# A change to a kernel

A Trainium2 kernel in raw Bass. Each change is traced through the code before it is run; then its result is given, and at the end why.

## The inputs

From the reference program:

~~~python
kernel_name = 'mk_prb_d1_jaxref_r8_cb12b9'
~~~

The reference program's inputs, by name, type and shape:

~~~text
L0_attn_x: float32 [2, 1024, 128]
L0_attn_wq: float32 [128, 1024]
L0_attn_wk_down: float32 [128, 64]
L0_attn_wv_down: float32 [128, 64]
L0_attn_wk_up: float32 [32, 128]
L0_attn_wv_up: float32 [32, 128]
L0_attn_wo: float32 [1024, 128]
L0_ffn_Wqkv: float32 [6, 128, 3072]
L0_ffn_q_scale: float32 [6, 64]
L0_ffn_k_scale: float32 [6, 64]
L0_ffn_Wo: float32 [6, 1024, 128]
L0_ffn_ln_g: float32 [6, 128]
L0_ffn_ln_b: float32 [6, 128]
L0_ffn_W1: float32 [6, 128, 682]
L0_ffn_b1: float32 [6, 682]
L0_ffn_W2: float32 [6, 341, 128]
L0_ffn_b2: float32 [6, 128]
~~~

## The kernel

This version passes the check below. Parts that the changes do not touch are left out, as marked.

~~~python
from contextlib import ExitStack
import numpy as np
import concourse.bass as bass
from concourse import mybir
F32 = mybir.dt.float32
F32R = mybir.dt.float32r
BF16 = mybir.dt.bfloat16
ALU = mybir.AluOpType
ACT = mybir.ActivationFunctionType
AXX = mybir.AxisListType.X
AXXY = mybir.AxisListType.XY
P = 128
B, T, D = 2, 1024, 128
NT = T // P
TILES = B * NT
GH, KV, GD, LAT = 8, 2, 128, 32
REP = GH // KV
G_SCALE = float(GD) ** -0.5
DEPTH, LH, LD, WIN = 6, 16, 64, 32
HALF = LD // 2
HD = LH * LD
NP = LH // 2
NW = P // WIN
QK_SCALE = 8.0
FF = int(D * 4 * 2 / 3)
FJ = [(0, 128), (128, 128), (256, FF - 256)]
CH = 512
NC = B * T // CH
NEG = -1.0e30
C_SH, C_ID, C_LAST, C_CAUS, C_1, C_MASK = 0, 1, 128, 160, 288, 289
C_N = C_MASK + 2 * 64
# ... lines 32 to 37 stand in the diff
STEPS = DEPTH * TILES + 11
NSTEP = B * KV * (NT // 2) * REP
# ... lines 40 to 46 stand in the diff
    c[:, C_ID:C_ID + P] = np.eye(P)
    c[:, C_1] = 1.0
# ... lines 49 to 51 left out
    first = inside & ((i[:, None] >= WIN) | (k >= WIN))
# ... lines 53 to 61 left out
    scale = np.power(base[None, :], power[:, None])
    cos, sin = np.cos(freqs), np.sin(freqs)
    eight = f(QK_SCALE)
    tabs = [cos / scale, cos / scale, -sin / scale, sin / scale,
            eight * cos * scale, eight * cos * scale, -sin * scale * eight, sin * scale * eight]
    tabs = np.concatenate(tabs, axis=1).astype(f).reshape(NT, P, 4 * LD).transpose(1, 0, 2)
    return c, np.ascontiguousarray(tabs)
def build(nc, x, wqT, wkd4, wvd, wkuT, wvuT, wo, wqk, wvo, w1, w2, par, sca, cst_d, tab_d, out):
    ctx = ExitStack()
    with ctx:
        def sb(name, shape, dtype=F32):
            return ctx.enter_context(nc.sbuf_tensor(name, shape, dtype))
        def sem(name):
            return ctx.enter_context(nc.semaphore(name))
        cst = sb("cst", [P, C_N])
# ... lines 77 to 83 stand in the diff
        qkraw = sb("qkraw", [P, 2, HD])
        w1w = sb("w1w", [P, B * T], F32R)
        W1H, W1L = w1w[:, 0:2 * FF], w1w[:, 2 * FF:4 * FF]
        W1 = sb("W1", [P, 2 * FF])
        W2 = sb("W2", [P, 2, 3, D])
# ... lines 89 to 99 stand in the diff
        ident = cst[:, C_ID:C_ID + P]
        caus = cst[:, C_CAUS:C_CAUS + P]
# ... lines 102 to 105 left out
        small = sb("small", [P, 512])
# ... lines 107 to 109 left out
        rs = small[:, 64:64 + 7 * 33].rearrange("p (k n) -> p k n", k=7)
        rin = small[:, 370:436].rearrange("p (i n) -> p i n", i=2)
        nmax = small[:, 328:344]
        den = small[:, 344:360]
        st6 = small[:, 360:366]
# ... lines 115 to 133 stand in the diff
        gptL = [arena[:, o:o + REP * NT * P].rearrange("p (h k t) -> p h k t", h=REP, k=NT) for o in (0, 13056)]
        gptS = [arena[:, o:o + REP * NT // 2 * P].rearrange("p (h k t) -> p h k t", h=REP, k=NT // 2) for o in (6144, 11008)]
        X = arena[:, 4096:6144].rearrange("p (b t) -> p b t", b=B)
# ... lines 137 to 151 left out
        def bk(i):
            return banks[:, 512 * i:512 * i + 512]
        def two(i):
            return banks[:, 512 * i:512 * i + 1024]
        def halves(i):
            return two(i).rearrange("p (o k t) -> p k o t", o=2, k=NP)
        s = {}
        for n in ("gw_mm ln_xT wvo_mm gL_mm gS_mm gA_mm gB_mm gC_mm gK_mm gQ_mm gV_mm gX_mm gy_mm go_mm "
                  "gw_cp x_init wvo_cp gK_up gQ_up graw va_cp gL_exp gS_exp gA_cp grc_cp "
                  "st_bn st_ag st_eps ln_x0 rs_0 ln_mr gK_lo gQ_lo gL_max gS_max gB_cp gC_cp grec gy_n g_add "
# ... lines 162 to 177 stand in the diff
        def after(eng, name, n):
            if n > 0:
                eng.wait_ge(s[name], n)
# ... lines 181 to 183 left out
        def is_tile(G):
            return 0 <= G <= LAST_TILE
        def chunk_at(G, lag):
            c = (G - lag) // 4
            return c if (G - lag) % 4 == 0 and 0 <= c < DEPTH * NC else None
# ... lines 189 to 191 left out
        def columns(c):
            b, t0 = divmod(c % NC * CH, T)
# ... lines 194 to 217 left out
        for it in range(B * KV - 1):
# ... lines 219 to 233 left out
        def _(sp):
# ... lines 235 to 270 left out
            def place_queries(it, z):
# ... lines 272 to 277 left out
                for h in range(REP):
                    for o, part in ((0, stH), (1, stL), (2, stH), (3, stL)):
                        sp.dma_start(gQ[h][LAT * o:LAT * (o + 1), CH * z:CH * (z + 1)].bitcast(F32), part[LAT * h:LAT * (h + 1), :].bitcast(F32))\
                          .then_inc(gQ_in[h], 16)
# ... lines 282 to 288 stand in the diff
            load_w2(1)
            load_par(0)
            load_par(1)
            sp.wait_ge(s["wk_L"], 1)
            sp.wait_ge(s["wq_L"], 1)
            sp.dma_start(WVO0, wvo[0]).then_inc(wvo_in, 16)
# ... lines 295 to 301 stand in the diff
                    sp.wait_ge(s["wk_L"], l + 1)
                    sp.wait_ge(s["wq_L"], l + 1)
# ... lines 304 to 312 left out
                if n == 3 and l + 1 < DEPTH:
                    sp.wait_ge(s["tab"], 8 * l + 8)
                    load_scales(l + 1)
                if n == 10 and 0 < l and l + 1 < DEPTH:
                    sp.wait_ge(s["f_mm"], NC * l)
                    load_w2(l + 1)
# ... lines 319 to 325 stand in the diff
            sp.wait_ge(out_in, 16 * NC)
        @block.gpsimd
        def _(pool):
            pool.memset(xs[:, :, 0:1], 0.0).then_inc(s["zeroed"], 1)
            pool.memset(zrow[:, :], 0.0).then_inc(s["zeroed"], 1)
            def rounded(w, wH, name):
# ... lines 332 to 340 stand in the diff
                pool.tensor_tensor(xsL[:, b, t0:t0 + CH], xs[:, b, t0:t0 + CH], xsH[:, b, t0:t0 + CH], ALU.subtract)\
                    .then_inc(s["xs_L"], 1)
# ... lines 343 to 349 left out
            def shifted(c):
                b, t0 = divmod(c * CH, T)
                pool.wait_ge(s["x_init"], c + 1)
                x = columns(c)
                pool.tensor_copy(xs[0:64, b, t0:t0 + CH], x[0:64, :]).then_inc(s["xs"], 1)
                pool.wait_ge(s["zeroed"], 2)
                pool.wait_ge(s["xs"], 2 * c + 1)
                pool.tensor_copy(xs[64:128, b, t0 + 1:t0 + 1 + CH], x[64:128, :]).then_inc(s["xs"], 1)
                pool.wait_ge(s["xs"], 2 * c + 2)
            def upper_first(c):
                b, t0 = divmod(c * CH, T)
                pool.wait_ge(s["xs"], 2 * c + 2)
                rounded(xs[:, b, t0:t0 + CH], xsH[:, b, t0:t0 + CH], "xs_H")
            def lower_weights(l, z, nameH, nameL):
                pool.wait_ge(s[nameH], l + 1)
                pool.tensor_tensor(qkL[:, z, :], qkraw[:, z, :], qkH[:, z, :], ALU.subtract).then_inc(s[nameL], 1)
# ... lines 366 to 368 left out
            for z, (upper, lower) in enumerate((("wk_H", "wk_L"), ("wq_H", "wq_L"))):
                rounded(qkraw[:, z, :], qkH[:, z, :], upper)
                lower_weights(0, z, upper, lower)
# ... lines 372 to 378 stand in the diff
                pool.wait_ge(s["gK_lo"], 2 * it + z + 1)
            def split_queries(it, z):
# ... lines 381 to 385 left out
                pool.tensor_tensor(stL, raw[1], stH, ALU.subtract).then_inc(s["gQ_lo"], 1)
# ... lines 387 to 393 left out
            for c in range(2):
# ... lines 395 to 401 stand in the diff
            def over(a, k):
                return a.rearrange("p (h o) -> p h o", o=1).to_broadcast([P, LH, k])
# ... lines 404 to 415 left out
            def scale_probs(k):
                if is_tile(k):
# ... lines 418 to 420 left out
                    pool.tensor_tensor(p, p, d, ALU.mult).then_inc(s["p_nrm"], 1)
            def rotate_keys(k):
                if is_tile(k):
                    pool.wait_ge(s["k_s"], k + 1)
                    pool.tensor_tensor(kc, kc, ks, ALU.add).then_inc(s["k_add"], 1)
            def rotate_queries(k):
# ... lines 427 to 446 stand in the diff
                        pool.wait_ge(s["k_ss"], k + 1)
                        pool.wait_ge(s["q_ss"], k + 1)
                    after(pool, "ln_eps", k - 3)
                    after(pool, "rk", k)
                    pool.tensor_scalar(rs[:, 0, :], rin[:, k % 2, :], 1e-24, None, ALU.max).then_inc(s["r_cl"], 1)
                    pool.wait_ge(s["r_cl"], k + 1)
                    pool.tensor_scalar(rs[:, 1, :].bitcast(mybir.dt.int32), rs[:, 0, :].bitcast(mybir.dt.int32), -0.5,
                                       float(0x5F3759DF), ALU.mult, ALU.add).then_inc(s["r_y0"], 1)
# ... lines 455 to 464 left out
                    pool.tensor_tensor(rs[:, 4, :], rs[:, 1, :], rs[:, 6, :], ALU.mult).then_inc(s["rk"], 1)
# ... lines 466 to 469 left out
                    pool.tensor_tensor(heads(kc), heads(kc), over(rs[:, 4, 0:LH], LD), ALU.mult).then_inc(s["k_nrm"], 1)
# ... lines 471 to 474 left out
                    pool.tensor_tensor(heads(qc), heads(qc), over(rs[:, 4, LH:2 * LH], LD), ALU.mult).then_inc(s["q_nrm"], 1)
# ... lines 476 to 486 left out
            def shifted_lower(c):
                if c is not None and c < (DEPTH - 1) * NC:
                    lower_shifted(c + NC)
# ... lines 490 to 499 stand in the diff
                next_key_weights(G)
# ... lines 501 to 506 left out
        def _(act):
# ... lines 508 to 510 left out
            def columns_in(g4, bank):
                b, t0 = divmod(4 * g4, NT)
                act.activation(X[:, b, P * t0:P * (t0 + 4)], bk(bank), ACT.Copy).then_inc(s["x_init"], 1)
# ... lines 514 to 516 left out
            def unit_out(unit):
                kind, n, z = unit
                bank = bank_of(unit)
# ... lines 520 to 526 stand in the diff
                if kind == "Q":
                    act.wait_ge(s["gQ_mm"], 2 * n + z + 1)
                    if n == 0:
                        for h in range(REP * z):
                            act.wait_ge(gQ_in[h], 64)
                        act.activation(stH, bk(bank), ACT.Copy).then_inc(s["gQ_up"], 1)
# ... lines 533 to 545 left out
            def shifted(c, x):
                b, t0 = divmod((c % NC) * CH, T)
# ... lines 548 to 614 left out
            def square_queries(k):
                if is_tile(k):
                    act.wait_ge(s["q_mm"], k + 1)
                    after(act, "q_ss", k)
                    act.activation(sqq, two(0), ACT.Square).then_inc(s["q_sq"], 1)
            def next_query_upper(k):
                if is_tile(k) and k % TILES == TILES - 1 and k < LAST_TILE:
                    act.wait_ge(s["q_mm"], k + 1)
                    upper_weights(k // TILES + 1, 1, "wq_H")
# ... lines 624 to 632 stand in the diff
                    after(act, "s_mm", k)
                    act.activation(qT.rearrange("p k (o t) -> p k o t", o=2), halves(2), ACT.Copy).then_inc(s["qT_cp"], 1)
            def copy_probs(k):
                if is_tile(k):
                    act.wait_ge(s["pt_mm"], k + 1)
                    after(act, "o_mm", k)
# ... lines 639 to 646 stand in the diff
            def copy_values_upper(k):
                if is_tile(k):
                    copy_values(k, 1)
            def mask_scores(k):
                if is_tile(k):
                    mask = masks[0 if tile_at(k)[1] == 0 else 1].rearrange("p (e k) -> p e k", e=1).to_broadcast([P, LH, 64])
                    act.wait_ge(s["v_cp0"], k + 1)
                    act.wait_ge(s["v_cp1"], k + 1)
# ... lines 655 to 661 stand in the diff
                    folded_upper(k // TILES + 1, 0)
            def next_folded_upper(k):
                if is_tile(k) and k % TILES == TILES - 1 and k < LAST_TILE:
                    folded_upper(k // TILES + 1, 1)
            def exponentials(k):
                if is_tile(k):
                    act.wait_ge(s["s_sub"], k + 1)
                    act.activation(prob[:, k % 2, :], prob[:, k % 2, :], ACT.Exp).then_inc(s["s_exp"], 1)
            def copy_layer(c):
                if c is not None and c < (DEPTH - 1) * NC:
                    act.wait_ge(s["xT_mm"], c + 1)
                    shifted(c + NC, bk(XT_BANK))
            def copy_columns(k):
# ... lines 675 to 684 stand in the diff
                    after(act, "rk", k)
                    act.activation(rs[:, 5, :], rs[:, 3, :], ACT.Ln).then_inc(s["y_ln"], 1)
                    act.wait_ge(s["y_ln"], k + 1)
                    act.activation(rs[:, 6, :], rs[:, 5, :], ACT.Exp, scale=-0.5).then_inc(s["y_exp"], 1)
                    if k == LAST_TILE + 4:
                        act.preload_act_table_set("gelu_and_others")
            def gelu(c, j):
                if c is not None:
                    m = FJ[j][1]
# ... lines 694 to 702 stand in the diff
                act.wait_ge(par_in[l % 2], 16 * (l // 2) + 16)
                for j in range(3):
                    after(act, f"a_mm{j}", NC * l)
                act.activation(W1H[:, :], W1[:, :], ACT.Copy, scale=parv[:, l % 2, V_G:V_G + 1]).then_inc(s["w1_H"], 1)
# ... lines 707 to 713 left out
            act.wait_ge(s["ones"], 2)
            for G in range(STEPS):
                next_key_upper(G)
# ... lines 717 to 723 stand in the diff
                copy_keys(G - 1)
# ... lines 725 to 729 left out
                next_folded_lower(G - 1)
                mask_scores(G - 1)
# ... lines 732 to 740 stand in the diff
                x, h, y, q = (w[:, k, 0:n] for k in range(4))
                dve.tensor_scalar(h, x, -0.5, None, ALU.mult).then_inc(s[name], 1)
                dve.tensor_scalar(y.bitcast(mybir.dt.int32), x.bitcast(mybir.dt.int32), -0.5, float(0x5F3759DF),
                                  ALU.mult, ALU.add).then_inc(s[name], 1)
                for k in range(3):
                    dve.wait_ge(s[name], count + 3 * k + 2)
                    dve.tensor_tensor(q, y, y, ALU.mult).then_inc(s[name], 1)
# ... lines 748 to 752 left out
            def moments_of(b):
# ... lines 754 to 761 left out
                dve.tensor_scalar(rs[:, 0, NT * b:NT * (b + 1)], gag[:, NT * b:NT * (b + 1), 1], 1e-5, None, ALU.add).then_inc(s["st_eps"], 1)
                dve.wait_ge(s["st_eps"], b + 1)
# ... lines 764 to 770 stand in the diff
                dve.wait_ge(s["gQ_up"], 2 * it + z + 1)
                dve.tensor_tensor(stL, bk(bank), stH, ALU.subtract).then_inc(s["gQ_lo"], 1)
# ... lines 773 to 827 left out
                    peak_short(t + 1)
            reciprocals(PAIRS - 1)
            scale_outputs(PAIRS - 2)
            add_outputs(PAIRS - 2)
            dve.memset(gl[2][64:128, :], 1.0).then_inc(s["ones"], 1)
            dve.memset(rin[:, :, :], 1.0).then_inc(s["ones"], 1)
            dve.wait_ge(s["ones"], 2)
            def heads(a):
                return a.rearrange("p (h k) -> p h k", h=LH)
            def swapped(a):
                return a.rearrange("p (h z k) -> p h z k", h=LH, z=2)[:, :, ::-1, :]
# ... lines 839 to 887 left out
            def maxima(k):
                if is_tile(k):
                    dve.wait_ge(s["s_mm"], k + 1)
                    dve.reduce_max(nmax[:, :], two(4).rearrange("p (h k) -> p h k", h=LH), AXX).then_inc(s["s_max"], 1)
            def subtract(k):
                if is_tile(k):
                    after(dve, "pt_mm", k - 1)
                    dve.wait_ge(s["s_max"], k + 1)
                    dve.tensor_tensor(prob[:, k % 2, :].rearrange("p (z h c) -> p z h c", z=2, h=LH),
# ... lines 897 to 911 stand in the diff
                    dve.wait_ge(s["ln_ag"], k + 1)
                    dve.wait_ge(s["r_cl"], k + 3)
                    dve.tensor_scalar(rin[:, k % 2, 32:33], ag[:, k % 2, 1:2], 1e-5, None, ALU.add).then_inc(s["ln_eps"], 1)
            def w1_lower(l):
                dve.wait_ge(s["w1_H"], l + 1)
                dve.scalar_tensor_tensor(W1L[:, :], W1[:, :], parv[:, l % 2, V_G:V_G + 1], W1H[:, :], ALU.mult,
                                         ALU.subtract).then_inc(s["w1_L"], 1)
            def gated(c, j):
                if c is not None:
                    m = FJ[j][1]
# ... lines 922 to 928 stand in the diff
                    biases(c // NC + 1)
# ... lines 930 to 940 left out
            cosine_keys(0)
# ... lines 942 to 962 stand in the diff
                next_w1_lower(ahead_at(G, 13))
# ... lines 964 to 969 left out
        def _(pe):
            def mm(o, l, r, start=True, stop=True):
                return pe.matmul(o, l, r, start=start, stop=stop)
            pe.wait_ge(lat_wq, 32)
            for kv in range(KV):
                for h in range(REP):
                    ins = mm(bk(6)[:, P * kv + LAT * h:P * kv + LAT * (h + 1)], gwqT[:, kv * REP + h, :], gwku)
            ins.then_inc(s["gw_mm"], 1)
            pe.wait_ge(c_in, 16)
            def input_columns(g4, bank):
                for k in range(4):
                    ins = pe.transpose(bk(bank)[:, P * k:P * k + P], Xt[:, 4 * g4 + k, :], ident)
# ... lines 982 to 985 left out
            def unit_in(unit):
# ... lines 987 to 999 left out
                if kind == "V":
                    pe.wait_ge(lat_w, 48)
                    pe.wait_ge(s["x_init"], 2 * n + 2)
                    for t in range(NT):
                        ins = mm(o[:, 2 * LAT * t:2 * LAT * (t + 1)], X[:, n, P * t:P * (t + 1)], gwv)
# ... lines 1005 to 1010 left out
            freed = {}
# ... lines 1012 to 1014 left out
            def products(l, r):
# ... lines 1016 to 1018 left out
                for q in range(4):
                    for o in range(2):
# ... lines 1021 to 1027 stand in the diff
                for j in range(3):
                    after(pe, f"gl{j}", NC * l)
                    after(pe, f"h{j}", NC * l)
                claim(7)
                for k in range(6):
                    j0, m = FJ[k % 3]
                    at = j0 + FF * (k // 3)
                    ins = mm(bk(7)[0:m, k:k + 1], W1[:, at:at + m], parv[:, l % 2, V_B:V_B + 1])
                ins.then_inc(s["b1_mm"], 1)
                freed[7] = ("b1", l + 1)
            def projected(k, z):
                b, i = tile_at(k)
                xH, xL = xsH[:, b, P * i:P * (i + 1)], xsL[:, b, P * i:P * (i + 1)]
                claim(0, 1)
                for h in range(2):
# ... lines 1043 to 1045 left out
                    ins = mm(bk(h), xL, qkH[:, z, c0:c1], False, True)
                return ins
            def project_keys(k):
                if is_tile(k):
                    pe.wait_ge(s["xs_L"], k // 4 + 1)
                    pe.wait_ge(s["wk_L"], k // TILES + 1)
                    projected(k, 0).then_inc(s["k_mm"], 1)
                    freed[0] = freed[1] = ("k_s", k + 1)
            def score_row(o, it, h, i):
                n = (i + 1) * P
# ... lines 1056 to 1062 stand in the diff
                if t == 0:
                    pe.wait_ge(s["x_init"], 2)
                if t == 0:
                    pe.wait_ge(s["gmask"], 2)
                if p == 0 and h == 0:
                    pe.wait_ge(s["gK_lo"], 2 * it + 2)
# ... lines 1069 to 1076 left out
            def turn(unit, src, nb):
                o = bk(bank_of(unit))
                pe.wait_ge(s[vacated(unit)[0]], vacated(unit)[1])
                for k in range(nb):
                    ins = pe.transpose(o[:, P * k:P * (k + 1)], src[:, P * k:P * (k + 1)], ident)
# ... lines 1082 to 1166 left out
            def transposes(src):
                claim(2, 3)
                for k in range(NP):
                    for o in range(2):
                        r = slice(64 * o, 64 * o + 64)
                        ins = pe.transpose(bk(2 + o)[:, 64 * k:64 * (k + 1)], src[r, P * k:P * (k + 1)], ident[r, r])
# ... lines 1173 to 1183 left out
            def transpose_queries(k):
                if is_tile(k):
                    pe.wait_ge(s["q_nrm"], k + 1)
                    transposes(qc).then_inc(s["qT_mm"], 1)
                    freed[2] = freed[3] = ("qT_cp", k + 1)
            def transpose_probs(k):
                if is_tile(k):
# ... lines 1191 to 1220 stand in the diff
                if is_tile(k):
                    values(k, 0)
            def values_upper(k):
                if is_tile(k):
                    values(k, 1)
# ... lines 1226 to 1233 stand in the diff
                        for m in range(NQ):
                            for w in range(NW):
                                ins = pe.matmul(bk(PV_BANK)[WIN * w:WIN * (w + 1), 0:D], ptile[:, NQ * z + m, WIN * w:WIN * (w + 1)],
                                                block_of(k, w - 1 + z)[:, D * m:D * (m + 1)],
                                                start=(z, m) == (0, 0), stop=(z, m) == (1, NQ - 1), skip_group_check=True)
                    ins.then_inc(s["o_mm"], 1)
# ... lines 1240 to 1246 left out
            def ln_columns(k):
                if is_tile(k):
# ... lines 1249 to 1272 stand in the diff
                    for j in range(3):
                        pe.wait_ge(s[f"h{j}"], c + 1)
                    claim(DN_BANK)
                    for t in range(4):
                        for j in range(3):
                            m = FJ[j][1] + (j == 2)
                            ins = mm(bk(DN_BANK)[:, P * t:P * (t + 1)], gl[j][0:m, P * t:P * (t + 1)], W2[0:m, c // NC % 2, j, :], j == 0, j == 2)
# ... lines 1280 to 1284 left out
            def layer_columns(c):
                if c is not None and c < (DEPTH - 1) * NC:
                    pe.wait_ge(s["x_new"], c + 1)
                    claim(XT_BANK)
                    for k in range(4):
                        ins = pe.transpose(bk(XT_BANK)[:, P * k:P * (k + 1)], Xt[:, c % NC * 4 + k, :], ident)
                    ins.then_inc(s["xT_mm"], 1)
                    freed[XT_BANK] = ("xs", 2 * (c + NC) + 2)
            for G in range(STEPS):
# ... lines 1294 to 1304 left out
                up_value(chunk_at(G, 12), 1)
                next_products_lower(G - 2)
# ... lines 1307 to 1317 stand in the diff
_OUT = ("out_0_dram", (B, T, D))
def kernel(L0_attn_x, L0_attn_wq, L0_attn_wk_down, L0_attn_wv_down, L0_attn_wk_up, L0_attn_wv_up, L0_attn_wo,
# ... lines 1320 to 1338 left out
    cst, tabs = shape_constants()
    ins = {
        "x": a(L0_attn_x),
        "wqT": a(L0_attn_wq).T,
        "wkd4": np.broadcast_to(a(L0_attn_wk_down).reshape(D, KV, 1, LAT), (D, KV, 4, LAT)).reshape(D, KV, 4 * LAT),
        "wvd": a(L0_attn_wv_down),
        "wkuT": a(L0_attn_wk_up).T,
# ... lines 1346 to 1366 left out
~~~

## The check

Each version is built for the chip and then run in the instruction-level simulator with its race detector on. The run must end, and the outputs must be finite and agree with the reference within bounds. A version can fail by a data race, a semaphore race, a deadlock, NaN or inf, wrong values, a read of memory that it has not written, or a refusal by the build. The simulator fills memory that was never written with NaN and refuses most reads of bytes that still belong to an earlier tile.

## Change 1, to the kernel above

~~~diff
--- before.py
+++ after.py
@@ -32,6 +32,7 @@
 (V_G, V_B, V_B1A, V_B1G) = 0, 1, 2, 5
 V_N = 8
 RV = 6
+KB = 6
 NQ = 4
 STEPS_OF_LAYER = TILES
 LAST_TILE = DEPTH * TILES - 1
@@ -40,7 +41,8 @@
 PAIRS = B * KV * (NT // 2)
 PAIRS_OF_BATCH = KV * (NT // 2)
 PV_BANK, V_BANK, XT_BANK, DN_BANK = 6, 4, 7, 7
-LAST_GELUS = (1, 2,)
+GATE_BANK, VALUE_BANK = (6, 7, 7), (6, 7, 6)
+LAST_GELU = 2
 def shape_constants():
     c = np.zeros((P, C_N), np.float32)
     i = np.arange(P)
@@ -77,7 +79,6 @@
         parv = sb("parv", [P, 2, V_N])
         b1p = sb("b1p", [P, 6])
         sca_s = sb("sca_s", [P, 4 * LD])
-        tabc = sb("tabc", [P, NT, 4 * LD])
         tabs = sb("tabs", [P, NT, 4 * LD])
         qkH = sb("qkH", [P, 2, HD], F32R)
         qkL = sb("qkL", [P, 2, HD], F32R)
@@ -89,11 +90,14 @@
         xsH = sb("xsH", [P, B, T + 1], F32R)
         xsL = sb("xsL", [P, B, T + 1], F32R)
         xs = sb("xs", [P, B, T + 1])
-        xnw = sb("xnw", [P, 4 * CH], F32R)
-        xnH, xnL = (xnw[:, 2 * CH * i:2 * CH * (i + 1)].rearrange("p (f n) -> p f n", f=2) for i in range(2))
-        M = sb("M", [P, NQ, NQ, D])
+        xnw = sb("xnw", [P, 3 * CH], F32R)
+        quarters = [xnw[:, CH * i:CH * (i + 1)] for i in range(3)] + [w1w[:, 4 * FF:4 * FF + CH]]
+        xnH, xnL = quarters[0:2], quarters[2:4]
+        MH = sb("MH", [P, NQ, NQ, D], F32R)
         gq2 = sb("gq2", [P, 2, T], F32R)
-        gK = [xnw[:, T * z:T * (z + 1)] for z in range(2)]
+        ML = gq2.rearrange("p z t -> p (z t)").rearrange("p (q m n) -> p q m n", q=NQ, m=NQ)
+        vst = sb("vst", [P, 2, 2 * CH])
+        gK = [quarters[0:2], quarters[2:4]]
         gQ = [xsH[:, 1, 0:T], xsL[:, 1, 0:T], gq2[:, 0, :], gq2[:, 1, :]]
         stH, stL = (w1w[:, CH * z:CH * (z + 1)] for z in range(2))
         identR, causR = (w1w[:, 2 * CH + P * z:2 * CH + P * (z + 1)] for z in range(2))
@@ -115,19 +119,19 @@
         ag = small[:, 366:370].rearrange("p (i n) -> p i n", i=2)
         g6 = small[:, 370:466].rearrange("p (t k) -> p t k", k=6)
         gag = small[:, 466:498].rearrange("p (t k) -> p t k", k=2)
+        nmr = small[:, 498:500]
         lns = sb("lns", [P, 2, D])
         lnx = sb("lnx", [P, D])
         zrow = sb("zrow", [1, D // 2])
-        xnf = sb("xnf", [P, D])
-        arena = sb("arena", [P, 19200])
-        kT = arena[:, 0:1280].rearrange("p (k t) -> p k t", k=NP)
-        qT = arena[:, 1280:2304].rearrange("p (k t) -> p k t", k=NP)
-        kc, ks, qc, qs = (arena[:, 2304 + HD * i:2304 + HD * (i + 1)] for i in range(4))
-        sqk, sqq = (arena[:, 6400 + HD * i:6400 + HD * (i + 1)] for i in range(2))
-        ptile = arena[:, 8448:9472].rearrange("p (k t) -> p k t", k=NP)
-        gl = [arena[:, 9472 + CH * j:9472 + CH * (j + 1)] for j in range(3)]
-        vw = arena[:, 11008:11008 + RV * HD].rearrange("p (s n) -> p s n", s=RV)
-        WVO = arena[:, 17152:19200].rearrange("p (z k n) -> p z k n", z=2, k=NP)
+        arena = sb("arena", [P, 19456])
+        kT = arena[:, 0:NP * KB * WIN].rearrange("p (k t) -> p k t", k=NP)
+        qT = arena[:, 1536:2560].rearrange("p (k t) -> p k t", k=NP)
+        kc, ks, qc, qs = (arena[:, 2560 + HD * i:2560 + HD * (i + 1)] for i in range(4))
+        sqk, sqq = (arena[:, 6656 + HD * i:6656 + HD * (i + 1)] for i in range(2))
+        ptile = arena[:, 8704:9728].rearrange("p (k t) -> p k t", k=NP)
+        gl = [arena[:, 9728 + CH * j:9728 + CH * (j + 1)] for j in range(3)]
+        vw = arena[:, 11264:11264 + RV * HD].rearrange("p (s n) -> p s n", s=RV)
+        WVO = arena[:, 17408:19456].rearrange("p (z k n) -> p z k n", z=2, k=NP)
         def block_of(k, b):
             n = NW * k + b
             return vw[:, n // 2 % RV, 512 * (n % 2):512 * (n % 2 + 1)]
@@ -162,16 +166,17 @@
                   "zeroed gmask ln_x1").split():
             s[n] = sem(n)
         for n in ("k_mm q_mm kT_mm qT_mm s_mm pt_mm o_mm lnB_mm g_mm0 g_mm1 g_mm2 a_mm0 a_mm1 a_mm2 f_mm M_mm b1_mm v_mm0 v_mm1 xT_mm "
-                  "k_sq q_sq kT_cp qT_cp s_exp pt_cp xn_cp xn_H y_sq y_ln y_exp gl0 gl1 gl2 xs xs_H wk_H wq_H w1_H M_H v_cp0 v_cp1 s_msk "
+                  "k_sq q_sq kT_cp qT_cp s_exp pt_cp xn_H y_sq y_ln y_exp gl0 gl1 gl2 xs xs_H wk_H wq_H w1_H M_H M_L v_cp0 v_cp1 s_msk "
                   "s_sum s_inv k_c k_s k_ss q_c q_s q_ss r_cl r_y0 r_q r_r s_max s_sub ln_x ln_bn ln_ag ln_eps "
                   "x1 h0 h1 h2 x_new b1 fin_add ones "
-                  "p_nrm k_add q_add look rk k_nrm q_nrm xn_L tab xs_L wk_L wq_L w1_L pads vw_0").split():
+                  "p_nrm k_add q_add look rk k_nrm q_nrm row_mr xn_L tab xs_L wk_L wq_L w1_L pads vw_0").split():
             s[n] = sem(n)
         c_in, qk_in, wvo_in, w1_in, sca_in, tab_in = (
             sem(n) for n in ("c_in", "qk_in", "wvo_in", "w1_in", "sca_in", "tab_in"))
         w2_in = [sem("w2_in0"), sem("w2_in1")]
         par_in = [sem("par_in0"), sem("par_in1")]
         rows_in = [sem("rows_in0"), sem("rows_in1")]
+        v_in = [sem("v_in0"), sem("v_in1")]
         lat_w, lat_wq, lat_k, out_in = (sem(n) for n in ("lat_w", "lat_wq", "lat_k", "out_in"))
         gQ_in = [sem(f"gQ_in{h}") for h in range(REP)]
         xl_in = [sem(f"xl_in{i}") for i in range(4)]
@@ -282,7 +287,7 @@
             place_queries(0, 0)
             load_qk(0)
             load_scales(0)
-            sp.dma_start(tabc[:, :, :], tab_d).then_inc(tab_in, 16)
+            sp.dma_start(tabs[:, 0:NT // 2, :], tab_d[:, 0:NT // 2, :]).then_inc(tab_in, 16)
             place_queries(0, 1)
             load_w1(0)
             load_w2(0)
@@ -295,7 +300,27 @@
             for it in range(1, B * KV):
                 for z in range(2):
                     place_queries(it, z)
+            sp.wait_ge(s["gK_lo"], 2 * B * KV)
+            sp.wait_ge(s["gQ_lo"], 2 * B * KV)
+            sp.dma_start(tabs[:, NT // 2:NT, :], tab_d[:, NT // 2:NT, :]).then_inc(tab_in, 16)
+            def load_table(k):
+                l, n = divmod(k, TILES)
+                if 0 <= k <= LAST_TILE and n >= NT and l + 1 < DEPTH:
+                    sp.wait_ge(s["q_s"], k + 1)
+                    sp.wait_ge(s["tab"], NT * (l + 1) + n - NT)
+                    sp.dma_start(tabs[:, n - NT, :], tab_d[:, n - NT, :]).then_inc(tab_in, 16)
+            def place_values(k, g):
+                if k <= LAST_TILE:
+                    sp.wait_ge(s[f"v_cp{g}"], k + 1)
+                    after(sp, "o_mm", k - 1)
+                    for q in range(2 * g, 2 * g + 2):
+                        for w in range(NW):
+                            sp.dma_start(block_of(k, w)[WIN * q:WIN * (q + 1), :], vst[WIN * w:WIN * (w + 1), g, CH * (q % 2):CH * (q % 2 + 1)])\
+                              .then_inc(v_in[g], 16)
             out_t = out.rearrange("b (t p) d -> p (b t) d", p=P)
+            for k in range(2):
+                for g in range(2):
+                    place_values(k, g)
             for k in range(LAST_TILE + 1):
                 l, n = divmod(k, TILES)
                 if n == 2 and l + 1 < DEPTH:
@@ -319,7 +344,10 @@
                 if n == 12 and l > 0 and l + 1 < DEPTH:
                     sp.wait_ge(s["x_new"], NC * l)
                     load_par(l + 1)
+                place_values(k + 2, 0)
                 rows_in_place(k)
+                place_values(k + 2, 1)
+                load_table(k + 3)
             for c in range(NC):
                 sp.wait_ge(s["fin_add"], c + 1)
                 sp.dma_start(out_t[:, 4 * c:4 * c + 4, :], res[:, 4 * c:4 * c + 4, :]).then_inc(out_in, 16)
@@ -332,9 +360,9 @@
                 one = cst[:, C_1:C_1 + 1].to_broadcast([P, w.shape[-1]])
                 pool.tensor_tensor(wH, w, one, ALU.mult).then_inc(s[name], 1)
             def scale_table(l, n, count):
-                pool.wait_ge(tab_in, 16)
+                pool.wait_ge(tab_in, 16 * (1 + n // (NT // 2)) if l == 0 else 32 + 16 * (NT * (l - 1) + n + 1))
                 pool.wait_ge(sca_in, 16 * l + 16)
-                pool.tensor_tensor(tabs[:, n, :], tabc[:, n, :], sca_s[:, :], ALU.mult).then_inc(s["tab"], 1)
+                pool.tensor_tensor(tabs[:, n, :], tabs[:, n, :], sca_s[:, :], ALU.mult).then_inc(s["tab"], 1)
             def lower_shifted(c):
                 b, t0 = divmod((c % NC) * CH, T)
                 pool.wait_ge(s["xs_H"], c + 1)
@@ -372,7 +400,7 @@
             pool.wait_ge(s["wq_L"], 1)
             def split_keys(it, z):
                 pool.wait_ge(s["graw"], 4 * it + z - 3)
-                k = gK[it % 2][:, CH * z:CH * (z + 1)]
+                k = gK[it % 2][z]
                 rounded(raw[0], k, "gK_up")
                 pool.wait_ge(s["gK_up"], 2 * it + z + 1)
                 pool.tensor_tensor(k[64:128, :], raw[0][64:128, :], k[64:128, :], ALU.subtract).then_inc(s["gK_lo"], 1)
@@ -395,7 +423,7 @@
                 upper_first(c)
                 lower_shifted(c)
             pool.wait_ge(s["k_mm"], 1)
-            pool.memset(kT[:, :, 0:WIN], 0.0).then_inc(s["look"], 1)
+            pool.memset(kT[:, :, (KB - 1) * WIN:KB * WIN], 0.0).then_inc(s["look"], 1)
             pool.wait_ge(s["ones"], 2)
             def heads(a):
                 return a.rearrange("p (h k) -> p h k", h=LH)
@@ -427,20 +455,11 @@
                 if is_tile(k):
                     pool.wait_ge(s["q_s"], k + 1)
                     pool.tensor_tensor(qc, qc, qs, ALU.add).then_inc(s["q_add"], 1)
-            def lower_columns(k):
-                if is_tile(k):
-                    at, f = k % 4 * P, k // 4 % 2
-                    pool.wait_ge(s["xn_H"], k + 1)
-                    pool.tensor_tensor(xnL[:, f, at:at + P], xnf[:, :], xnH[:, f, at:at + P], ALU.subtract)\
-                        .then_inc(s["xn_L"], 1)
-            def lookback(k):
-                if is_tile(k) and k > 0:
-                    pool.wait_ge(s["s_mm"], k)
-                    if k % NT == 0:
-                        pool.memset(kT[:, :, 0:WIN], 0.0).then_inc(s["look"], 1)
-                    else:
-                        pool.wait_ge(s["kT_cp"], k)
-                        pool.tensor_copy(kT[:, :, 0:WIN], kT[:, :, P:P + WIN]).then_inc(s["look"], 1)
+            def row_shifts(k):
+                if is_tile(k):
+                    pool.wait_ge(s["rk"], k + 5)
+                    pool.tensor_scalar(nmr[:, k % 2:k % 2 + 1], ag[:, k % 2, 0:1], rs[:, 4, 32:33], -1.0, ALU.mult, ALU.mult)\
+                        .then_inc(s["row_mr"], 1)
             def seeds(k):
                 if is_tile(k) or is_tile(k - 4):
                     if is_tile(k):
@@ -490,10 +509,9 @@
             for G in range(STEPS):
                 first_steps(G)
                 clear_values(G)
-                lower_columns(G - 6)
                 refine(G - 1)
+                row_shifts(G - 5)
                 scale_keys(G - 1)
-                lookback(G - 1)
                 rotate_queries(G - 1)
                 next_query_weights(G - 1)
                 shifted_lower(chunk_at(G, 14))
@@ -520,7 +538,7 @@
                 if kind == "K":
                     act.wait_ge(s["gK_mm"], 2 * n + z + 1)
                     if n == 0:
-                        act.activation(gK[0][:, CH * z:CH * (z + 1)], bk(bank), ACT.Copy).then_inc(s["gK_up"], 1)
+                        act.activation(gK[0][z], bk(bank), ACT.Copy).then_inc(s["gK_up"], 1)
                     else:
                         after(act, "gK_lo", 2 * n + z)
                         act.activation(raw[0], bk(bank), ACT.Copy).then_inc(s["graw"], 1)
@@ -624,9 +642,11 @@
             def copy_keys(k):
                 if is_tile(k):
                     act.wait_ge(s["kT_mm"], k + 1)
-                    act.wait_ge(s["look"], k + 1)
-                    act.activation(kT[:, :, WIN:WIN + P].rearrange("p k (o t) -> p k o t", o=2), halves(2), ACT.Copy)\
-                       .then_inc(s["kT_cp"], 1)
+                    after(act, "s_mm", k)
+                    first = NW * k % KB // 2
+                    at = kT.rearrange("p k (o t) -> p k o t", t=2 * WIN)
+                    at = at[:, :, 2::-2, :] if first == 2 else at[:, :, first:first + 2, :]
+                    act.activation(at, halves(2), ACT.Copy).then_inc(s["kT_cp"], 1)
             def copy_queries_T(k):
                 if is_tile(k):
                     act.wait_ge(s["qT_mm"], k + 1)
@@ -639,8 +659,9 @@
                     act.activation(ptile.rearrange("p k (o t) -> p k o t", o=2), halves(2), ACT.Copy).then_inc(s["pt_cp"], 1)
             def copy_values(k, g):
                 act.wait_ge(s[f"v_mm{g}"], k + 1)
-                after(act, "o_mm", k - 2 + g)
-                act.activation(vw[:, (2 * k + g) % RV, :], two(V_BANK), ACT.Copy).then_inc(s[f"v_cp{g}"], 1)
+                if k:
+                    act.wait_ge(v_in[g], P * k)
+                act.activation(vst[:, g, :], two(V_BANK), ACT.Copy).then_inc(s[f"v_cp{g}"], 1)
             def copy_values_lower(k):
                 if is_tile(k):
                     copy_values(k, 0)
@@ -655,7 +676,7 @@
                     act.activation(two(4).rearrange("p (h k) -> p h k", h=LH), mask, ACT.Copy).then_inc(s["s_msk"], 1)
             def folded_upper(l, r):
                 act.wait_ge(s["M_mm"], 2 * l + r + 1)
-                act.activation(M.rearrange("p q (o r) n -> p o q r n", r=2)[:, :, :, r, :],
+                act.activation(MH.rearrange("p q (o r) n -> p o q r n", r=2)[:, :, :, r, :],
                                two(2).rearrange("p (o q n) -> p o q n", o=2, q=NQ), ACT.Copy).then_inc(s["M_H"], 1)
             def next_folded_lower(k):
                 if is_tile(k) and k % TILES == TILES - 1 and k < LAST_TILE:
@@ -675,10 +696,14 @@
                 if is_tile(k):
                     at, f = k % 4 * P, k // 4 % 2
                     act.wait_ge(s["lnB_mm"], k + 1)
-                    after(act, "xn_L", k)
                     after(act, "f_mm", k // 4 - 1)
-                    act.activation(xnf[:, :], bk(6)[:, 0:P], ACT.Copy).then_inc(s["xn_cp"], 1)
-                    act.activation(xnH[:, f, at:at + P], bk(6)[:, 0:P], ACT.Copy).then_inc(s["xn_H"], 1)
+                    act.activation(xnH[f][:, at:at + P], bk(6)[:, 0:P], ACT.Copy).then_inc(s["xn_H"], 1)
+            def normalise_rows(k):
+                if is_tile(k):
+                    act.wait_ge(s["row_mr"], k + 1)
+                    after(act, "lnB_mm", k)
+                    act.activation(lnx[:, :], lns[:, k % 2, :], ACT.Identity, bias=nmr[:, k % 2:k % 2 + 1], scale=rs[:, 4, 32:33])\
+                       .then_inc(s["ln_x"], 1)
             def roots(k):
                 if is_tile(k) or is_tile(k - 4):
                     act.wait_ge(s["r_r"], k + 1)
@@ -694,9 +719,9 @@
                     after(act, "f_mm", c)
                     act.wait_ge(s["b1"], c // NC + 1)
                     act.wait_ge(s[f"g_mm{j}"], c + 1)
-                    act.activation(gl[j][0:m, :], bk(6 + j % 2)[0:m, :], ACT.Gelu, bias=b1p[0:m, 3 + j:4 + j])\
+                    act.activation(gl[j][0:m, :], bk(GATE_BANK[j])[0:m, :], ACT.Gelu, bias=b1p[0:m, 3 + j:4 + j])\
                        .then_inc(s[f"gl{j}"], 1)
-                    if j in LAST_GELUS and c < DEPTH * NC - 1:
+                    if j == LAST_GELU and c < DEPTH * NC - 1:
                         act.preload_act_table_set("natural_log_exp_and_others")
             def upper_w1(l):
                 act.wait_ge(w1_in, 16 * l + 16)
@@ -717,7 +742,7 @@
                 gelu(chunk_at(G, 10), 0)
                 if G:
                     square_keys(G)
-                gelu(chunk_at(G, 10), 1)
+                gelu(chunk_at(G, 10), 2)
                 copy_layer(chunk_at(G, 13))
                 shifted_upper(chunk_at(G, 13))
                 exponentials(G - 2)
@@ -732,9 +757,10 @@
                 roots(G)
                 next_query_upper(G)
                 next_w1_upper(ahead_at(G, 12))
+                gelu(chunk_at(G, 9), 1)
                 copy_probs(G - 2)
+                normalise_rows(G - 4)
                 next_folded_upper(G - 1)
-                gelu(chunk_at(G, 10), 2)
         @block.vector
         def _(dve):
             def rsqrt(w, n, name, count):
@@ -764,7 +790,7 @@
             def key_lower(it, z):
                 bank = bank_of(("K", it, z))
                 dve.wait_ge(s["gK_up"], 2 * it + z + 1)
-                k = gK[it % 2][64:128, CH * z:CH * (z + 1)]
+                k = gK[it % 2][z][64:128, :]
                 dve.tensor_tensor(k, bk(bank)[64:128, :], k, ALU.subtract).then_inc(s["gK_lo"], 1)
             def query_lower(it, z):
                 bank = bank_of(("Q", it, z))
@@ -897,15 +923,26 @@
                                       two(4).rearrange("p (h z c) -> p z h c", z=2, h=LH),
                                       nmax[:, :].rearrange("p (z h c) -> p z h c", z=1, c=1).to_broadcast([P, 2, LH, WIN]),
                                       ALU.subtract).then_inc(s["s_sub"], 1)
-            def normalise_rows(k):
-                if is_tile(k):
-                    dve.wait_ge(s["rk"], k + 5)
-                    after(dve, "lnB_mm", k)
-                    dve.scalar_tensor_tensor(lnx[:, :], lns[:, k % 2, :], ag[:, k % 2, 0:1],
-                                             rs[:, 4, 32:33].to_broadcast([P, D]), ALU.subtract, ALU.mult).then_inc(s["ln_x"], 1)
+            def lower_columns(k):
+                if is_tile(k):
+                    at, f = k % 4 * P, k // 4 % 2
+                    dve.wait_ge(s["xn_H"], k + 1)
+                    dve.tensor_tensor(xnL[f][:, at:at + P], bk(6)[:, 0:P], xnH[f][:, at:at + P], ALU.subtract).then_inc(s["xn_L"], 1)
+            def folded_lower(l, r):
+                dve.wait_ge(s["M_H"], 2 * l + r + 1)
+                m = [a.rearrange("p q (o r) n -> p o q r n", r=2)[:, :, :, r, :] for a in (MH, ML)]
+                dve.tensor_tensor(m[1], two(2).rearrange("p (o q n) -> p o q n", o=2, q=NQ), m[0], ALU.subtract).then_inc(s["M_L"], 1)
+            def next_folded_lower(k):
+                if is_tile(k) and k % TILES == TILES - 1 and k < LAST_TILE:
+                    folded_lower(k // TILES + 1, 0)
+            def next_folded_upper(k):
+                if is_tile(k) and k % TILES == TILES - 1 and k < LAST_TILE:
+                    folded_lower(k // TILES + 1, 1)
             def moments(k):
                 if is_tile(k):
                     dve.wait_ge(rows_in[k % 2], 48 * (k // 2) + 48)
+                    after(dve, "row_mr", k - 1)
+                    after(dve, "ln_x", k - 1)
                     dve.bn_stats(st6[:, :], lns[:, k % 2, :]).then_inc(s["ln_bn"], 1)
                     dve.wait_ge(s["ln_bn"], k + 1)
                     dve.bn_aggr(ag[:, k % 2, :], st6[:, :]).then_inc(s["ln_ag"], 1)
@@ -922,7 +959,7 @@
                     dve.wait_ge(s[f"a_mm{j}"], c + 1)
                     dve.wait_ge(s[f"gl{j}"], c + 1)
                     dve.wait_ge(s["b1"], c // NC + 1)
-                    dve.scalar_tensor_tensor(gl[j][0:m, :], bk(6 + j % 2)[0:m, :], b1p[0:m, j:j + 1], gl[j][0:m, :],
+                    dve.scalar_tensor_tensor(gl[j][0:m, :], bk(VALUE_BANK[j])[0:m, :], b1p[0:m, j:j + 1], gl[j][0:m, :],
                                              ALU.add, ALU.mult).then_inc(s[f"h{j}"], 1)
             def next_biases(c):
                 if c is not None and c % NC == NC - 1 and c < DEPTH * NC - 1:
@@ -942,21 +979,25 @@
             dve.wait_ge(s["xs"], 2 * NC)
             sine_keys(0)
             scale_outputs(PAIRS - 1)
+            folded_lower(0, 0)
             add_outputs(PAIRS - 1)
+            folded_lower(0, 1)
             for G in range(STEPS):
                 if G == 1:
                     biases(0)
                 moments(G - 5)
                 sum_queries(G - 1)
                 cosine_queries(G - 1)
+                lower_columns(G - 6)
                 gated(chunk_at(G, 12), 1)
                 gated(chunk_at(G, 11), 0)
                 sine_queries(G - 1)
                 residual(chunk_at(G, 13))
                 gated(chunk_at(G, 12), 2)
-                normalise_rows(G - 5)
+                next_folded_lower(G - 2)
                 maxima(G - 2)
                 subtract(G - 2)
+                next_folded_upper(G - 2)
                 if G:
                     cosine_keys(G)
                 next_biases(chunk_at(G, 12))
@@ -1021,7 +1062,7 @@
                         h = slice(64 * o, 64 * o + 64)
                         ins = mm(bk(2 + o)[:, P * q:P * (q + 1)], w[h, 0, 4 * r + q, :], w[h, 1, 4 * r + q, :])
                 ins.then_inc(s["M_mm"], 1)
-                freed[2] = freed[3] = ("M_H", 2 * l + r + 1)
+                freed[2] = freed[3] = ("M_L", 2 * l + r + 1)
             def shifts(l):
                 pe.wait_ge(w1_in, 16 * l + 16)
                 pe.wait_ge(par_in[l % 2], 16 * (l // 2) + 16)
@@ -1056,7 +1097,7 @@
                 q = query_tile(h, i)
                 for k in range(0, n, CH):
                     w = min(CH, n - k)
-                    mm(o[:, k:k + w], q, gK[it % 2][:, k:k + w], True, k + w < n)
+                    mm(o[:, k:k + w], q, gK[it % 2][k // CH][:, 0:w], True, k + w < n)
                 return mm(o[:, n - P:n], identR, causR, False, True)
             def score_long(t):
                 it, p, h = long_at(t)
@@ -1191,30 +1232,37 @@
                     pe.wait_ge(s["p_nrm"], k + 1)
                     transposes(prob[:, k % 2, :]).then_inc(s["pt_mm"], 1)
                     freed[2] = freed[3] = ("pt_cp", k + 1)
+            def key_pair(r, j, n):
+                n = n % KB
+                if n + 1 < KB:
+                    return kT[r, j, WIN * n:WIN * (n + 2)]
+                return kT[r, j, :].rearrange("p (b t) -> p b t", b=KB)[:, KB - 1::1 - KB, :]
             def scores(k):
                 if is_tile(k):
                     pe.wait_ge(s["kT_cp"], k + 1)
                     pe.wait_ge(s["qT_cp"], k + 1)
                     pe.wait_ge(s["s_msk"], k + 1)
+                    pe.wait_ge(s["look"], 1)
                     for j in range(NP):
                         for w in range(NW):
                             for o in range(2):
                                 r = slice(64 * o, 64 * o + 64)
                                 ins = pe.matmul(bk(4 + o)[WIN * w:WIN * (w + 1), 64 * j:64 * (j + 1)],
-                                                qT[r, j, WIN * w:WIN * (w + 1)], kT[r, j, WIN * w:WIN * w + 64],
+                                                qT[r, j, WIN * w:WIN * (w + 1)], key_pair(r, j, NW * k + w - 1),
                                                 start=False, stop=True, skip_group_check=True)
                     ins.then_inc(s["s_mm"], 1)
                     freed[4] = freed[5] = ("s_sub", k + 1)
             def values(k, g):
                 b, i = tile_at(k)
-                pe.wait_ge(s["xs"], 2 * (k // 4) + 2)
-                pe.wait_ge(s["M_H"], 2 * (k // TILES) + 2)
+                pe.wait_ge(s["xs_L"], k // 4 + 1)
+                pe.wait_ge(s["M_L"], 2 * (k // TILES) + 2)
                 claim(V_BANK, V_BANK + 1)
+                xH, xL = xsH[:, b, P * i:P * (i + 1)], xsL[:, b, P * i:P * (i + 1)]
                 for z in range(2):
-                    t0 = P * i + 64 * g + WIN * z
-                    for q in range(NQ):
-                        ins = pe.matmul(bk(V_BANK + z)[WIN * q:WIN * (q + 1), :], xs[:, b, t0:t0 + WIN],
-                                        M[:, q, :, :].rearrange("p m n -> p (m n)"), start=True, stop=True, skip_group_check=True)
+                    mH, mL = (a[:, 2 * g + z, :, :].rearrange("p m n -> p (m n)") for a in (MH, ML))
+                    mm(bk(V_BANK + z), xH, mH, True, False)
+                    mm(bk(V_BANK + z), xH, mL, False, False)
+                    ins = mm(bk(V_BANK + z), xL, mH, False, True)
                 ins.then_inc(s[f"v_mm{g}"], 1)
                 freed[V_BANK] = freed[V_BANK + 1] = (f"v_cp{g}", k + 1)
             def values_lower(k):
@@ -1226,8 +1274,8 @@
             def weigh(k):
                 if is_tile(k):
                     pe.wait_ge(s["pt_cp"], k + 1)
-                    pe.wait_ge(s["v_cp0"], k + 1)
-                    pe.wait_ge(s["v_cp1"], k + 1)
+                    for g in range(2):
+                        pe.wait_ge(v_in[g], P * (k + 1))
                     pe.wait_ge(s["vw_0"], 1)
                     claim(PV_BANK)
                     for z in range(2):
@@ -1249,24 +1297,24 @@
                     pe.wait_ge(s["ln_x"], k + 1)
                     claim(6)
                     pe.transpose(bk(6)[:, 0:P], lnx[:, :], ident).then_inc(s["lnB_mm"], 1)
-                    freed[6] = ("xn_H", k + 1)
+                    freed[6] = ("xn_L", k + 1)
             def up(c, j, at, name):
                 m = FJ[j][1]
-                f, i = c % 2, 6 + j % 2
+                f, i = c % 2, (VALUE_BANK if at < FF else GATE_BANK)[j]
                 pe.wait_ge(s["w1_L"], c // NC + 1)
                 pe.wait_ge(s["xn_L"], 4 * c + 4)
                 claim(i)
-                mm(bk(i)[0:m, :], W1H[:, at:at + m], xnH[:, f, :], True, False)
-                mm(bk(i)[0:m, :], W1L[:, at:at + m], xnH[:, f, :], False, False)
-                mm(bk(i)[0:m, :], W1H[:, at:at + m], xnL[:, f, :], False, True).then_inc(s[name], 1)
+                mm(bk(i)[0:m, :], W1H[:, at:at + m], xnH[f], True, False)
+                mm(bk(i)[0:m, :], W1L[:, at:at + m], xnH[f], False, False)
+                mm(bk(i)[0:m, :], W1H[:, at:at + m], xnL[f], False, True).then_inc(s[name], 1)
             def up_gate(c, j):
                 if c is not None:
                     up(c, j, FF + FJ[j][0], f"g_mm{j}")
-                    freed[6 + j % 2] = (f"gl{j}", c + 1)
+                    freed[GATE_BANK[j]] = (f"gl{j}", c + 1)
             def up_value(c, j):
                 if c is not None:
                     up(c, j, FJ[j][0], f"a_mm{j}")
-                    freed[6 + j % 2] = (f"h{j}", c + 1)
+                    freed[VALUE_BANK[j]] = (f"h{j}", c + 1)
             def down(c):
                 if c is not None:
                     pe.wait_ge(w2_in[c // NC % 2], 16 * (c // NC // 2) + 16)
@@ -1307,11 +1355,11 @@
                 down(chunk_at(G, 13))
                 transpose_probs(G - 3)
                 up_value(chunk_at(G, 12), 2)
-                up_gate(chunk_at(G, 11), 2)
                 scores(G - 2)
                 next_products_upper(G - 2)
                 if G:
                     project_keys(G)
+                up_gate(chunk_at(G, 10), 2)
                 next_shifts(chunk_at(G, 12))
                 layer_columns(chunk_at(G, 13))
                 transpose_keys(G - 1)
~~~

### Trace

1. The hunks, in order.
- Constants: `KB = 6`; `GATE_BANK` and `VALUE_BANK` reassign PSUM banks 6 and 7; `LAST_GELU` replaces `LAST_GELUS`.
- Buffers: `tabc`, `xnf` and `M` go. `MH`, `vst` and `nmr` arrive, `ML` is a view of `gq2`, and `xnw` shrinks with its fourth quarter in `w1w`. The arena grows to 19456, with `kT` 0:1536, `qT`, `kc`…`qs`, `sqk`, `ptile`, `gl`, `vw` and `WVO` all moved up by 256.
- Semaphores: `M_L`, `row_mr` and `v_in` are added, `xn_cp` is removed.
- SP: the tables load in halves and then per tile; `place_values` moves `vst` to `vw`.
- Pool: `lookback` and `lower_columns` go, `row_shifts` arrives.
- ACT: ring writes of `kT`, values to `vst`, `normalise_rows`, gelu order.
- DVE: `lower_columns` and `folded_lower` arrive.
- PE: `key_pair`, `values` as three float32r products, new banks.

2. Key ring. `first = NW * k % KB // 2` gives 0, 2, 1 for k = 0, 1, 2. For 2 the slice `2::-2` selects pairs 2 and 0, that is blocks 4, 5, 0, 1, as tile 1 needs. `key_pair` at n = 5 selects blocks 5 and 0. Tile k with its lookback block needs five of six blocks. Does the write overtake a reader? `after(act, "s_mm", k)` waits for scores(k-1), and block 4k-1 survives. At k = 8 the lookback holds old finite keys rather than zeros, but `first = inside & ((i[:, None] >= WIN) | (k >= WIN))` masks them. Block 5 is zeroed before `look`, which `scores` awaits. Closed.

3. Value DMAs. Per tile and half there are 2 × 4 DMAs of +16, so 128 = `P`. `copy_values` waits `v_in[g]` ≥ 128k before rewriting `vst`, and `weigh` waits 128(k+1). No second tile's DMAs of the same g can be in flight, so the sum is exact. Twelve blocks hold three tiles. `after(sp, "o_mm", k - 1)` releases weigh(k-2), the last reader of tile k-3. The first trip writes 11264:13312 after `v_cp0`; the last, tile 95, is bounded by `LAST_TILE`. SP iteration k needs weigh(k), which needs only tiles already placed. Closed.

4. Tables. In layer 0 the count is 16 or 32; later it is 32 + 16(8(l-1)+n+1). `load_table` waits for the preceding scale, so one load is in flight at a time. For l = 0, n = 8 the wait is `tab` ≥ 8, and `q_s` frees the slot. The pool's call sites of `scale_table` are left out, so their order cannot be checked.

5. Row normalisation. `row_shifts(k)` runs after rk k+5. Can `nmr[k%2]` be rewritten while ACT reads it? rk k+5 implies `ln_eps` k+1, whose `moments(k)` waited `ln_x` ≥ k-1, so normalise(k-2) has finished. `ag` is guarded by `row_mr`. Columns 498:500 of `small` are clear of `gag`. ACT takes per-partition scale and bias operands, which the Trainium skill's ScalarE page allows. Closed.

6. Folded weights. After `next_products_lower(G-2)`, `transpose_probs` claims banks 2 and 3 and waits `M_L`. DVE reaches `next_folded_lower(G-2)` only after `gated(chunk_at(G, 12), 2)`, which needs a product issued on PE after that claim. Is that a cycle? The layer's last tile gives G ≡ 1 mod 16, while lag 12 fires only at G ≡ 0 mod 4, so that call is empty. `residual(chunk_at(G, 13))` does fire, but `down` stands before the claim. Closed for later layers. For layer 0, `folded_lower(0, 0)` follows `scale_outputs(PAIRS - 1)`, so the reuse of `gq2` is late; PE's place for products(0, 1) is left out.

7. Banks 6 and 7. Gate 2 claims bank 7 and waits for gl1, which ACT now issues at lag 9, one step ahead of gelu 0 and 2. Gelu 2 is the last of a chunk, so `LAST_GELU = 2` agrees. Value 1 in bank 7 waits for gl2. `freed[6] = ("xn_L", k + 1)` covers the new DVE read of bank 6, which itself waits `xn_H`. The lines with `up_gate` 0 and 1 are left out.

8. Arena aliases. `gptL`, `gptS` and `X` did not move. `gptL[0]` is 0:4096, `X` 4096:6144, `gptS[0]` 6144:8192, `gptS[1]` 11008:13056, `gptL[1]` 13056:17152. `gl[2]` used to be 9472+1024 = 10496 to 11008, ending exactly where `gptS[1]` begins. It is now 9728+1024 = 10752 to 11264. Columns 11008:11264 are shared with `gptS[1]`, head 0, key blocks 0 and 1 (128 columns each).

9. Who writes those columns? `dve.memset(gl[2][64:128, :], 1.0)` stands in the DVE prologue with no wait of its own. Before it come `reciprocals(PAIRS - 1)`, `scale_outputs(PAIRS - 2)` and `add_outputs(PAIRS - 2)`. `PAIRS` is 16, so pair 15 is not yet scaled: `scale_outputs(PAIRS - 1)` comes after the memset, after `cosine_keys(0)` and `sine_keys(0)`. With two buffers in alternation, pair 15 would use `gptS[1]`; the indexing line is left out.

10. Is the read of pair 15's transposed probabilities ordered before the memset? PE reads them in pair 15's output product, whose completion DVE would await in `scale_outputs(PAIRS - 1)`, too late. The calls named in step 9 concern pair 14, plus reciprocals of 15, which need row sums rather than that product. `add_outputs(PAIRS - 2)` would help only if PE issued pair 15's product before pair 14's projection; those lines are left out. PE completes its matmuls in program order, but that orders nothing on DVE without a semaphore.

11. Other moved pieces. `kc` at 2560 and the `kT` clearing follow k_mm ≥ 1; `ks` at 3584:4608 touches `X`, and `dve.wait_ge(s["xs"], 2 * NC)` precedes `sine_keys(0)`. `WVO` at 17408 lies above `gptL[1]`. The `w1w` quarter, 1364:1876, is clear of `stH`, `stL`, `identR` and `causR`. Only the `gl[2]` memset has lost its disjointness without gaining a wait.

12. Weighing. The key ring, value DMAs, `nmr` and fold hand-offs are guarded. The memset of ones over 11008:11264 in partitions 64 to 127 meets PE's read, or the copy that fills it, with no ordering in the printed lines. It would be met first, before the layer loop, as a race between DVE and the attention product. It remains a possibility, because an unprinted PE order could cover it. Lesser risks are the left-out table scaling and the PE prologue. The forecast is a data race.

Verdict before the run: it fails with a data race (chance of passing: 42 in 100).

### Result

The version failed with a data race.

~~~text
RaceCondition: Single-core race (core 0)
READ(arena) without proper synchronization with prior op WRITE(arena) which is DVE instruction #308, but this READ is only synchronized with DVE instructions through #307.
Prior Instruction I-11571 : DVE Memset out=[dt.float32@arena_set+1255936:[[19456, 64], [1, 512]]] mode=Const constant=1065353216  update:S[ones]++1
Current Instruction I-18428 :  PE Matmult wait:S[gC_cp]>=64 out=[dt.float32@banks_set+3712:[[4096, 32], [1, 128]]] in=[dt.float32@arena_set+11008:[[19456, 128], [1, 128]], dt.float32@arena_set+17696:[[19456, 128], [1, 32]]] start_tensor_calc=True stop_tensor_calc=False tile_size=(128, 32) tile_position=(0, 0) 
~~~

## Trying a fix

Steps 8 to 10 found this: the prior op, the DVE Memset of 64 partitions by 512 columns adding to `ones`, is `gl[2][64:128, :]`, now columns 10752:11264. The current PE Matmult reads 11008, the start of `gptS[1]`, after `gC_cp` reaches 64. The memset must follow that product; moving it behind `scale_outputs(PAIRS - 1)` likely supplies this, with `ones` counted anew.

~~~diff
--- before.py
+++ after.py
@@ -425,5 +425,5 @@
             pool.wait_ge(s["k_mm"], 1)
             pool.memset(kT[:, :, (KB - 1) * WIN:KB * WIN], 0.0).then_inc(s["look"], 1)
-            pool.wait_ge(s["ones"], 2)
+            pool.wait_ge(s["ones"], 1)
             def heads(a):
                 return a.rearrange("p (h k) -> p h k", h=LH)
@@ -720,4 +720,6 @@
                     act.wait_ge(s["b1"], c // NC + 1)
                     act.wait_ge(s[f"g_mm{j}"], c + 1)
+                    if j == 2:
+                        act.wait_ge(s["ones"], 2)
                     act.activation(gl[j][0:m, :], bk(GATE_BANK[j])[0:m, :], ACT.Gelu, bias=b1p[0:m, 3 + j:4 + j])\
                        .then_inc(s[f"gl{j}"], 1)
@@ -737,5 +739,5 @@
                     upper_shifted(c + NC)
             long_steps()
-            act.wait_ge(s["ones"], 2)
+            act.wait_ge(s["ones"], 1)
             for G in range(STEPS):
                 next_key_upper(G)
@@ -856,7 +858,6 @@
             scale_outputs(PAIRS - 2)
             add_outputs(PAIRS - 2)
-            dve.memset(gl[2][64:128, :], 1.0).then_inc(s["ones"], 1)
             dve.memset(rin[:, :, :], 1.0).then_inc(s["ones"], 1)
-            dve.wait_ge(s["ones"], 2)
+            dve.wait_ge(s["ones"], 1)
             def heads(a):
                 return a.rearrange("p (h k) -> p h k", h=LH)
@@ -980,4 +981,5 @@
             sine_keys(0)
             scale_outputs(PAIRS - 1)
+            dve.memset(gl[2][64:128, :], 1.0).then_inc(s["ones"], 1)
             folded_lower(0, 0)
             add_outputs(PAIRS - 1)
~~~

Behind `scale_outputs(PAIRS - 1)`, which likely waits for pair 15's product, the memset can no longer meet the read. Pool and ACT still start their loops on the `rin` memset, so no cycle through `tab` arises. Gelu 2 waits for both increments, and `gl2` then `h2` carry that order to `down`. The main risk is a second fault that the first hid, in the value DMAs, the table loads or left-out lines. Chance of passing: 60 in 100.

The patched version gave wrong values.

~~~text
output 0 (2, 1024, 128): relative error 5.806e-02 (under 2e-2 is asked for); farthest at (1, 16, 46): 4.495357513427734 for -3.6807937622070312
~~~

### A second try, on top of the first

The first fault is gone: the run reached its outputs, and another fault, hidden before, shows. The worst element, 4.495 for -3.681, lies at token 16 of batch 1, in the first window of tile 8. At such a tile the old `lookback` cleared the previous block (`k % NT == 0`). Change 1 clears ring block 5 once, before tile 0; `scores` waits only for `look` at 1. At tile 8, `key_pair` starts at block 31 % 6 = 1, which still holds keys of tile 7, and tile 16 meets the previous batch likewise. Step 2 counted on `first` masking them. Its use stands in left-out lines, so this cause is only likely. A repair supplies the clear for each batch start, after `scores(k - 1)` and before `scores(k)`, keeping the ring.

~~~diff
--- before.py
+++ after.py
@@ -456,4 +456,9 @@
                     pool.wait_ge(s["q_s"], k + 1)
                     pool.tensor_tensor(qc, qc, qs, ALU.add).then_inc(s["q_add"], 1)
+            def clear_lookback(k):
+                if is_tile(k) and k > 0 and k % NT == 0:
+                    at = (NW * k - 1) % KB * WIN
+                    pool.wait_ge(s["s_mm"], k)
+                    pool.memset(kT[:, :, at:at + WIN], 0.0).then_inc(s["look"], 1)
             def row_shifts(k):
                 if is_tile(k):
@@ -514,4 +519,5 @@
                 scale_keys(G - 1)
                 rotate_queries(G - 1)
+                clear_lookback(G - 1)
                 next_query_weights(G - 1)
                 shifted_lower(chunk_at(G, 14))
@@ -1245,5 +1251,5 @@
                     pe.wait_ge(s["qT_cp"], k + 1)
                     pe.wait_ge(s["s_msk"], k + 1)
-                    pe.wait_ge(s["look"], 1)
+                    pe.wait_ge(s["look"], k // NT + 1)
                     for j in range(NP):
                         for w in range(NW):
~~~

The clear waits for `s_mm` at k, so tile k-1 has been scored, and touches none of the four blocks that tile k writes; tile k+1 overwrites it only after `s_mm` at k+1. The count of `look` is 1 + k // 8, up to 12. The wait resembles the removed `lookback`, so a deadlock is unlikely. The large doubt is the mask: if it already gives these keys probability zero, the wrong values remain and the fault lies elsewhere. Chance of passing: 20 in 100.

The patched version passed the check.

The runs confirm both repairs in order: behind `scale_outputs(PAIRS - 1)` the race is gone, and with the clear the values agree. The patched version was not run on a chip. Why the mask does not suffice stays open, and both tries guessed at left-out lines. `mask_scores` prints the choice `masks[0 if tile_at(k)[1] == 0 else 1]`; the lines that fill `masks` are left out. At 11 batch starts, Pool again waits for earlier scores.

## Why change 1 failed

Two rules decide. An access must be ordered with every write that it overlaps. Before the change the memset needed no wait against the attention product: `gl[2]` ended at 11008, where `gptS[1]` starts. A chip could be harmed: the Trainium skill's overview calls unsynchronised access to the same memory a real hazard, and PE may read ones in place of probabilities (not run).

The second rule concerns values: when a slot is used again, an initial value holds only until the slot's next writer, so each sequence that needs it must set it again. The removed `lookback` did so with `pool.memset(kT[:, :, 0:WIN], 0.0)` at each batch start after the first. The ring's single clear served tile 0 alone. The two runs differ only by the clear with its waits, and they bear out that the old keys changed the result, though no run tried the waits alone; the reason within the mask is not printed.

The trace in hindsight. The forecast was right, and steps 8 to 10 decided it. Steps 9 and 10 rested on left-out indexing and PE order; the message settles that the product's read is not ordered with the memset. Step 10 pictured the read first; the message met the memset first.

Step 2 is false where it closes the key ring. It took the old finite keys at k = 8 to be harmless under `first`, but the run with the race mended still gave wrong values, and the patched version, which adds only the clear and its count, passed. Step 12 calls the key ring's hand-offs guarded; that holds for their order, not for the value that the lookback block must have. The patched version has neither fault.

To carry over. When views of a shared arena are shifted, recompute each view's end against the aliases that did not move, and for every new overlap look for a wait that orders the accesses that relied on being disjoint, set-up memsets included. When a fixed slot becomes a ring, keep each clear that the old slot received, unless the lines that make it needless can be read.
